# A change to a kernel

A Trainium2 kernel in raw Bass. Each change is traced through the code before it is run; then its result is given, and at the end why.

## The inputs

The reference program's inputs, by name, type and shape:

~~~text
L0_attn_x_bld: float32 [2, 1024, 128]
L0_attn_Wq: float32 [128, 16, 64]
L0_attn_Wkv_down: float32 [128, 32]
L0_attn_Wk_up: float32 [32, 16, 64]
L0_attn_Wv_up: float32 [32, 16, 64]
L0_attn_Wout: float32 [16, 64, 128]
L0_ffn_base_W: float32 [128, 128]
L0_ffn_base_b: float32 [128]
L0_ffn_shared_A: float32 [16, 128]
L0_ffn_shared_B: float32 [128, 16]
L0_ffn_routed_A: float32 [6, 16, 128]
L0_ffn_routed_B: float32 [6, 128, 16]
L0_ffn_router_W: float32 [6, 128]
L0_ffn_router_b: float32 [6]
L0_c: float32 [2, 128]
L0_wmod: float32 [128, 768]
L1_attn_in_proj_w: float32 [384, 128]
L1_attn_in_proj_b: float32 [384]
L1_attn_out_w: float32 [128, 128]
L1_attn_out_b: float32 [128]
L1_ffn_norm_w: float32 [128]
L1_ffn_w_macro: float32 [4, 128]
L1_ffn_w_micro: float32 [4, 2, 128]
L1_ffn_w1: float32 [8, 256, 128]
L1_ffn_w2: float32 [8, 128, 256]
L1_c: float32 [2, 128]
L1_wmod: float32 [128, 768]
~~~

## The kernel

This version passes the check below. Parts that the changes do not touch are left out, as marked.

~~~python
from contextlib import ExitStack
import numpy as np
import concourse.bass as bass
from concourse import mybir
F32 = mybir.dt.float32
F16 = mybir.dt.float16
BF16 = mybir.dt.bfloat16
ALU = mybir.AluOpType
ACT = mybir.ActivationFunctionType
AX = mybir.AxisListType
P = 128
B, L, D = 2, 1024, 128
T = B * L
NT = T // P
CH = 512
NC = T // CH
H0, C0, HD0 = 16, 32, 64
GR = 4
NG = B * H0 // GR
QB = L // P
# ... lines 21 to 23 left out
NEG = -1e30
LN_EPS = 1e-5
TILES = [
# ... lines 27 to 32 left out
]
NTL = len(TILES)
# ... lines 35 to 57 stand in the diff
UNITS = 2 * NC * E1
HALF = 2 * E1
# ... lines 60 to 64 left out
LATER_Q = [(n // 2, n % 2) for n in range(2, 2 * NG)]
def fills_of(k):
    return list(range(sum(SHARE[:k]), sum(SHARE[:k + 1])))
def later_q_of(k):
    return LATER_Q[2 * k:2 * k + 2]
def program(nc, a, out):
    with ExitStack() as ctx:
        def sb(name, shape, dt=F32):
            return ctx.enter_context(nc.sbuf_tensor(name, shape, dt))
        def sem(name):
            return ctx.enter_context(nc.semaphore(name))
        bank = [ctx.enter_context(nc.psum_tensor(f"bank{i}", [P, CH], F32)) for i in range(2)]
        stT = ctx.enter_context(nc.psum_tensor("stT", [P, 2, 2 * CH], F32))
# ... lines 78 to 84 stand in the diff
        xT = sb("xT", [P, T])
        xc = sb("xc", [P, T])
        sq = sb("sq", [P, T])
        rstd = sb("rstd", [P, T])
        hT = sb("hT", [P, T])
# ... lines 90 to 92 left out
        mod = sb("mod", [P, 2, 6, B])
# ... lines 94 to 102 left out
        earlier = sb("earlier", [P, E0, E0])
# ... lines 104 to 115 left out
        spread = sb("spread", [104, E1, P], F16)
        attn = ExitStack()
        def sa(name, shape, dt=F32):
            return attn.enter_context(nc.sbuf_tensor(name, shape, dt))
        wqT = sa("wqT", [HD0, H0, D])
# ... lines 121 to 131 stand in the diff
        q_lo0 = sa("q_lo0", [P, NG // 2, L], F16)
        q_hi = [q_hi0[:], xc[:].bitcast(F16).rearrange("p (g t) -> p g t", t=L)]
# ... lines 134 to 144 stand in the diff
        attn.close()
        lg = sb("lg", [P, NT, 12])
# ... lines 147 to 153 left out
        wxT = sb("wxT", [NR, T])
# ... lines 155 to 167 left out
        w1h = sb("w1h", [P, 2, E1 * F1], F16)
        w2h = sb("w2h", [P, 2, E1 * F1], F16)
        xnh = sb("xnh", [P, 2, T], F16)
        cT16 = sb("cT16", [104, T], F16)
        hid = sb("hid", [P, HB, 2 * CH])
        hidh = sb("hidh", [P, HH, 2, 2 * CH], F16)
        S = {n: sem(n) for n in (
# ... lines 175 to 186 stand in the diff
            "small_loaded", "w12_loaded", "consts_b", "logits", "exp_in", "exp_out", "weights_ready",
            "wx_turned", "wxT_ready", "low_product", "low_ready", "ffn_product", "ffn_ready", "x_ffn",
            "prep", "bias_product", "k_product", "k_biased", "hwin_ready", "q_product", "v_product", "q_ready", "k_ready",
            "v_ready", "s_product", "max_ready",
            "sub_ready", "exp_ready", "p_turned", "pT_ready", "o_product", "inv_ready",
            "o_ready", "att_product", "att_ready", "x_att",
            "w_hi", "w_lo", "dchain", "pchain")}
        E = {n: sem("e_" + n) for n in (
            "xn", "xn_hi", "xn_lo", "logits", "exp_in", "exp_out", "weights_ready", "cw_turned", "c_hi", "c_lo", "pre", "act",
            "hid_w", "hid_hi", "hid_lo_even", "hid_lo_odd", "y", "cb", "z")}
        x_final = sem("x_final")
# ... lines 198 to 207 stand in the diff
            return NC * k + (2 if name == "h" and k == 3 else 0) + v
        def next_half(u):
            g = u // HALF + 1
            return (g // 2, g % 2, u % HALF) if 0 <= u and g < 4 else (0, 0, -1)
        def need(eng, s, v):
            if not isinstance(v, int) or v > 0:
                eng.wait_ge(s, v)
        def windows(eng, body):
            def slot(j):
                body(j, lambda d: (j - d, (j - d) % 2) if 0 <= j - d < NT else None)
# ... lines 218 to 224 left out
        def shifted_pieces(c):
            b, at = c // 2, (c % 2) * CH
# ... lines 227 to 239 left out
        def _(sp):
            for c in range(NC):
                sp.dma_start(x_rows[:, 4 * c:4 * c + 4, :], x_dram[:, 4 * c:4 * c + 4, :]).then_inc(x_loaded[c], 16)
                if c == 0:
                    sp.dma_start(cT[:, 0, :], a["c0T"]).then_inc(S["c_loaded"], 16)
                    sp.dma_start(cT[:, 1, :], a["c1T"]).then_inc(S["c_loaded"], 16)
                if c == 1:
                    sp.dma_start(wmod[:, 0, :], a["wmod0"]).then_inc(S["c_loaded"], 16)
                    sp.dma_start(wmod[:, 1, :], a["wmod1"]).then_inc(S["c_loaded"], 16)
            sp.dma_start(wqT[:], a["wqT"]).then_inc(S["w_attn_loaded"], 16)
# ... lines 250 to 278 stand in the diff
            for c in range(NC):
                sp.wait_ge(S["out_rows"], c + 1)
                sp.dma_start(out_dram[:, 4 * c:4 * c + 4, :], x_rows[:, 4 * c:4 * c + 4, :]).then_inc(S["stored"], 16)
            sp.wait_ge(S["stored"], 16 * NC)
        @block.gpsimd
        def _(pool):
            pool.memset(identf[:], 0.0).then_inc(S["ident_step"], 1)
            pool.wait_ge(S["ident_step"], 1)
            pool.affine_select(out=identf[:], in_=identf[:], compare_op=ALU.not_equal, fill=1.0, base=0,
                               pattern=[[-1, P]], channel_multiplier=1).then_inc(S["ident_step"], 1)
# ... lines 289 to 302 stand in the diff
            pool.memset(wv_eo[:], 0.0).then_inc(W["pchain"], 1)
            pool.memset(ones_eo[:], 1.0).then_inc(W["pchain"], 1)
            pool.wait_ge(W["pchain"], 5)
            pool.affine_select(out=earlier[:], in_=earlier[:], compare_op=ALU.is_ge, fill=0.0, base=-1,
                               pattern=[[1, E0], [-1, E0]], channel_multiplier=0).then_inc(W["pchain"], 1)
            pool.affine_select(out=head_of[:], in_=head_of[:], compare_op=ALU.is_ge, fill=0.0, base=0,
                               pattern=[[-HD1, NH]], channel_multiplier=1).then_inc(W["pchain"], 1)
            pool.affine_select(out=spread[:], in_=spread[:], compare_op=ALU.not_equal, fill=1.0, base=0,
                               pattern=[[-1, E1], [0, P]], channel_multiplier=1).then_inc(W["pchain"], 1)
            pool.affine_select(out=ones_eo[:], in_=ones_eo[:], compare_op=ALU.is_ge, fill=0.0, base=0,
                               pattern=[[-WIN, 2], [0, HD1]], channel_multiplier=1).then_inc(W["pchain"], 1)
            pool.wait_ge(W["pchain"], 9)
            pool.affine_select(out=head_of[:], in_=head_of[:], compare_op=ALU.is_ge, fill=0.0, base=HD1 - 1,
                               pattern=[[HD1, NH]], channel_multiplier=-1).then_inc(W["pchain"], 1)
            pool.affine_select(out=spread[:], in_=spread[:], compare_op=ALU.not_equal, fill=1.0, base=-96,
                               pattern=[[-1, E1], [0, P]], channel_multiplier=1).then_inc(W["pchain"], 1)
            pool.affine_select(out=ones_eo[:], in_=ones_eo[:], compare_op=ALU.is_ge, fill=0.0, base=WIN - 1,
                               pattern=[[WIN, 2], [0, HD1]], channel_multiplier=-1).then_inc(W["pchain"], 1)
            pool.wait_ge(W["small_loaded"], 16 * 12)
# ... lines 322 to 359 stand in the diff
            pool.wait_ge(N["h"], norm_count(2, "h", h2_count))
            pool.wait_ge(W["k_biased"], NC)
            def window(j, stage):
                if stage(2):
                    i, q = stage(2)
                    need(pool, W["v_product"], i - 1)
                    pool.sem_inc(S["pool_passed"], 1)
                    pool.tensor_copy(hwin[:, q, :], hT[:, bass.ds(i * P, P)]).then_inc(W["hwin_ready"], 1)
                if stage(0):
                    i, q = stage(0)
                    need(pool, W["s_product"], i - 1)
                    pool.sem_inc(S["pool_passed"], 1)
# ... lines 372 to 383 left out
        def _(pe):
            mm = pe.matmul
# ... lines 386 to 398 left out
            def norm(k, x_ready, centre):
# ... lines 400 to 405 left out
                def var(c):
# ... lines 407 to 409 left out
                    mm(quad[2 + c % 2], mean_w[:], sq[:, c * CH:(c + 1) * CH], start=True, stop=True)\
                        .then_inc(N["var"], 1)
                for i in range(NC + 1):
                    if i < NC and centre:
                        mean(i)
# ... lines 415 to 421 stand in the diff
            pe.wait_ge(S["qk_ready"], 1)
            def latents(c):
                pe.wait_ge(N["h"], norm_count(0, "h", c + 1))
# ... lines 425 to 431 stand in the diff
                b = g // GR
                if n < 2:
                    pe.wait_ge(N["h"], norm_count(0, "h", c + 1))
                if n == 2:
                    pe.wait_ge(S["lat_ready"], NC)
                    pe.wait_ge(S["lat_top"], NC)
                if n >= 4:
                    pe.wait_ge(S["q_staged"], n - 3)
                mm(q_bank(n), qk[:, (g % GR) * P:(g % GR + 1) * P],
                   hT[:, b * L + c * CH:b * L + (c + 1) * CH], start=True, stop=True).then_inc(S["q_product"], 1)
            pe.wait_ge(N["ln"], norm_count(0, "ln", NC))
            queries(0, 0)
            queries(0, 1)
            for c in range(NC):
                latents(c)
            for i in range(NT):
                m = mm(bankY[:, i * C0:(i + 1) * C0], hT[:, i * P:(i + 1) * P], wkv[:, 0, :], start=True, stop=True)
            m.then_inc(S["latO_product"], 1)
            for g in range(H0 // GR):
                for j in range(GR):
                    h = GR * g + j
# ... lines 453 to 561 stand in the diff
            for i in range(NT):
                if i % 4 == 0:
                    pe.wait_ge(N["h"], norm_count(1, "h", i // 4 + 1))
                m = mm(bank[0][:, i * E0:(i + 1) * E0], hT[:, i * P:(i + 1) * P], rw[:], start=True, stop=True)
            m.then_inc(W["logits"], 1)
            lowb, outb = (bank[1], bankY), (bankM, bank[0])
            def low(c):
                if c >= 2:
                    pe.wait_ge(W["low_ready"], c - 1)
                mm(lowb[c % 2][0:NR, :], downT[:], hT[:, c * CH:(c + 1) * CH], start=True, stop=True)\
# ... lines 572 to 672 left out
            def logits(k, h):
                pe.wait_ge(E["xn"], NC * k + 2 * h + 2)
                need(pe, E["c_lo"], NC * k + 2 * h)
                for i in range(NT // 2):
                    at = (NT // 2 * h + i) * P
# ... lines 678 to 693 left out
            def first_product(u):
# ... lines 695 to 699 left out
                for f in range(2):
                    at = e * F1 + f * P
# ... lines 702 to 712 left out
            def second_product(u):
# ... lines 714 to 719 left out
                for n, (f, wp, hp) in enumerate([(f, *p) for f in range(2) for p in ((0, 0), (0, 1), (1, 0))]):
                    at = (2 * e + f) * P
# ... lines 722 to 764 left out
        def _(act):
            A = nc.scalar.activation
# ... lines 767 to 769 left out
            for c in range(NC):
                act.wait_ge(S["x_turned"], c + 1)
                A(xT[:, c * CH:(c + 1) * CH], quad[c], ACT.Copy).then_inc(S["xT_ready"], 1)
            def norm(k, eps, centre):
                for i in range(NC + 1):
                    if i < NC:
                        cs = slice(i * CH, (i + 1) * CH)
                        act.wait_ge(N["centred"], norm_count(k, "centred", i + 1))
                        A(sq[:, cs], xc[:, cs], ACT.Square).then_inc(N["squared"], 1)
                    if i >= 1:
                        cs = slice((i - 1) * CH, i * CH)
                        act.wait_ge(N["var"], norm_count(k, "var", i))
                        A(rstd[:, cs], quad[2 + (i - 1) % 2], ACT.Ln, bias=epsc[:, eps:eps + 1]).then_inc(N["ln"], 1)
                        act.wait_ge(N["ln"], norm_count(k, "ln", i))
                        A(rstd[:, cs], rstd[:, cs], ACT.Exp, scale=-0.5).then_inc(N["rstd"], 1)
            norm(0, 0, True)
            act.wait_ge(S["qk_product"], 1)
            A(qk[:], bank[0][:], ACT.Copy, scale=HD0 ** -0.5).then_inc(S["qk_ready"], 1)
# ... lines 788 to 794 stand in the diff
                act.wait_ge(S["q_product"], n + 1)
                A(q_hi[g // GR][:, g % GR, c * CH:(c + 1) * CH], q_bank(n), ACT.Copy).then_inc(S["q_hi_ready"], 1)
                if n >= 2:
                    need(act, S["q_lo_later"], n - 3)
                    A(q_stage[n % 2], q_bank(n), ACT.Copy).then_inc(S["q_staged"], 1)
            queries(0, 0)
# ... lines 801 to 854 stand in the diff
            act.wait_ge(W["w12_loaded"], 32)
            for dst, src in ((w1h, w1), (w2h, w2)):
                A(dst[:, 0, :], src[:], ACT.Copy, scale=UP).then_inc(W["w_hi"], 1)
            for c in range(NC):
                act.wait_ge(W["wx_turned"], c + 1)
                A(wxT[:, c * CH:(c + 1) * CH], quad[c][0:NR, :], ACT.Copy).then_inc(W["wxT_ready"], 1)
            outb = (bankM, bank[0])
            for c in range(NC):
# ... lines 863 to 865 left out
                A(ffn[:, c % 2, :], outb[c % 2][:], ACT.Identity, bias=bb[:]).then_inc(W["ffn_ready"], 1)
# ... lines 867 to 994 left out
        def _(dve):
# ... lines 996 to 1038 left out
            def latents(c):
                cs = slice(c * CH, (c + 1) * CH)
                dve.wait_ge(S["lat_hi"], c + 1)
                V.tensor_tensor(lat[64:96, cs], bank[c % 2][64:96, :], lat_hi[64:96, cs], ALU.subtract)\
                    .then_inc(S["lat_ready"], 1)
            def queries(g, c):
                n = 2 * g + c
                dve.wait_ge(S["q_hi_ready"], n + 1)
                cs = slice(c * CH, (c + 1) * CH)
                V.tensor_tensor(q_lo[g // GR][:, g % GR, cs], q_bank(n), q_hi[g // GR][:, g % GR, cs],
                                ALU.subtract).then_inc(S["q_lo_ready"], 1)
            queries(0, 0)
            queries(0, 1)
            for c in range(NC):
                latents(c)
            dve.wait_ge(S["vo_product"], 1)
# ... lines 1055 to 1106 stand in the diff
                ins.then_inc(W["dchain"], 1)
                dve.wait_ge(W["dchain"], chain2[0])
            def softmax_in(x, k):
                g, n = x.shape[2], x.shape[3]
                m = st[:, k, :, 0:g]
                then(V.tensor_reduce(m, x, AX.X, ALU.max))
                then(V.tensor_tensor(x, x, m.unsqueeze(3).broadcast_to([P, NT, g, n]), ALU.subtract))
# ... lines 1114 to 1230 left out
            HT = NT // 2
            lgh, prh = lg[:, 0:HT], pr[:, 0:HT]
            macro, micro = prh[:, :, 0:NGR], prh[:, :, NGR:12].rearrange("p t (g e) -> p t g e", e=2)
            stm, stu, best, den, first = st[:, 0, 0:HT, 0:1], st[:, 1, 0:HT], st[:, 2, 0:HT], st[:, 3, 0:HT], \
# ... lines 1235 to 1324 left out
            for u in range(UNITS):
                k, h, s = next_half(u - 1)
                at = u - 1
# ... lines 1328 to 1378 left out
~~~

## The check

Each version is built for the chip and then run in the instruction-level simulator with its race detector on. The run must end, and the outputs must be finite and agree with the reference within bounds. A version can fail by a data race, a semaphore race, a deadlock, NaN or inf, wrong values, a read of memory that it has not written, or a refusal by the build. The simulator fills memory that was never written with NaN and refuses most reads of bytes that still belong to an earlier tile.

## Change 1, to the kernel above

~~~diff
--- before.py
+++ after.py
@@ -35,23 +35,19 @@
 MASKED = {0: 0, 1: 1, 4: 2, 5: 3}
 SUB = 2 * NTL
 CHUNK_END = {1: 0, 5: 1}
-ROW_BLOCKS = [(7, 0, 2), (7, 3), (6, 1, 2), (6, 0, 3), (1, 4, 4), (5, 5)]
-assert sorted(i for step in ROW_BLOCKS for i in step) == [i for i in range(QB) for x in range(2)]
-def row_units():
-    units, share = [], []
-    for pair in range(GR // 2):
-        heads = [2 * pair] * QB
-        for step in ROW_BLOCKS:
-            for i in step:
-                units.append((heads[i], i))
-                heads[i] += 1
-            share.append(len(step))
-    return units, share
-UNITS_A, SHARE = row_units()
-NU = len(UNITS_A)
-NUH = NU * 2 // GR
-HEAD_FIRST = {j: min(n for n, u in enumerate(UNITS_A) if u[0] == j) for j in range(GR)}
-TURN_AT = (NTL, 1)
+BURSTS = [(6, 1), (5, 1), (6, 0), (7, 0), (7, 1), (4, 1), (1, 0), (2, 0), (3, 0), (4, 0), (5, 0), (0, 0)]
+NB = len(BURSTS)
+assert sorted(BURSTS) == [(i, h) for i in range(QB) for h in range(1 + (i >= 4))]
+PRE, EXTRA = NB + 2, (1, 3, 7, 9)
+STEPS = SUB * NG
+PROJECT = 6
+def bursts_of(t):
+    first = PRE + t + sum(x < t for x in EXTRA)
+    return [m for m in range(first, first + 1 + (t in EXTRA)) if m < NB * NG]
+def turn_of(t):
+    return next((m // NB for m in bursts_of(t - 1) if m % NB == NB - 1), None) if t else None
+def project_of(t):
+    return t // SUB - 1 if t % SUB == PROJECT and t >= SUB else None
 Q_LOTS = [(0, 1), (1, 2), (2, GR), (GR, NG)]
 FFN_NORMS = [(n, c) for ns, h in (((3, 4), 0), ((3, 4), 1), ((5,), 0), ((5,), 1)) for n in ns
              for c in (2 * h, 2 * h + 1)]
@@ -78,7 +74,11 @@
         bankY = ctx.enter_context(nc.psum_tensor("bankY", [P, CH], F32))
         bankM = ctx.enter_context(nc.psum_tensor("bankM", [P, CH], F32))
         quad = [stT[:, i // 2, (i % 2) * CH:(i % 2 + 1) * CH] for i in range(4)]
+        heads_max = stT[:].rearrange("p a (b t) -> p (a b) t", t=CH)
+        values_bank = (bankY, bankM)
         identf = sb("identf", [P, P])
+        identb = sb("identb", [P, P], BF16)
+        maskb = sb("maskb", [P, P], BF16)
         mean_w = sb("mean_w", [P, P])
         epsc = sb("epsc", [P, 2])
         x_rows = sb("x_rows", [P, NT, P])
@@ -121,11 +121,10 @@
         wkT = sa("wkT", [HD0, H0, C0])
         wvT = sa("wvT", [HD0, H0, C0])
         wo = sa("wo", [HD0, H0, D])
-        wkv = sa("wkv", [P, 3, C0])
+        wkv = sa("wkv", [P, GR, C0])
         qk = sa("qk", [P, H0 * C0])
         vo = sa("vo", [P, H0 // GR, D])
-        lat_hi = sa("lat_hi", [3 * C0, T], F16)
-        maskw = sa("maskw", [P, L], BF16)
+        lat_hi = sa("lat_hi", [P, T], F16)
         lat = sa("lat", [97, T], F16)
         latO = sa("latO", [P, NT, 2 * C0])
         q_hi0 = sa("q_hi0", [P, NG // 2, L], F16)
@@ -134,11 +133,11 @@
         q_lo = [q_lo0[:], sq[:].bitcast(F16).rearrange("p (g t) -> p g t", t=L)]
         q_st = sa("q_st", [97, B * H0, L], F16)
         probs = sa("probs", [P, 2, 2, 2 * CH])
+        part_max = sa("part_max", [P, 2, GR, QB])
         row_max = sa("row_max", [P, GR * QB])
-        neg_max = sa("neg_max", [2 * QB, 2, P], F16)
+        neg_max = sa("neg_max", [GR * QB, P], F16)
         y_raw = x_rows[:, 0:NT // 2, :].rearrange("p (c n) d -> p c (n d)", c=2)
         ln_sum = x_rows[:, NT // 2:NT, :].rearrange("p (c n) d -> p c (n d)", c=2)
-        y_part = rstd[:, 0:2 * CH].rearrange("p (v t) -> p v t", v=2)
         q_stage = [probs[:, r, 0, 0:CH] for r in range(2)]
         inv_sum = sa("inv_sum", [P, 2, CH])
         y_n = sa("y_n", [P, 2, CH])
@@ -175,12 +174,10 @@
             "c_loaded", "w_attn_loaded", "ident_step", "consts", "csil_step", "silu_ready", "mod_product",
             "gate_step", "x_turned", "xT_ready", "qk_product", "qk_ready", "vo_product", "vo_ready", "lat_product",
             "lat_hi", "lat_top", "lat_ready", "latO_product", "latO_ready", "q_product", "q_hi_ready", "q_lo_ready", "q_staged", "q_lo_later",
-            "scores_ready", "max_taken", "max_turned", "neg_max_ready",
-            "st_ready", "exp_done", "masked", "pv_done", "ln_done", "y_copied", "y_moved", "inv_ready", "y_n_ready",
+            "scores_ready", "max_taken", "row_max_ready", "max_turned", "max_placed", "neg_max_ready",
+            "st_ready", "exp_done", "masked", "pv_done", "ln_done", "y_moved", "inv_ready", "y_n_ready",
             "pool_passed", "proj_done", "x_updated", "out_turned", "out_rows", "stored")}
         x_loaded = [sem(f"x_loaded{c}") for c in range(NC)]
-        max_placed = [sem(f"max_placed{pair}") for pair in range(2)]
-        q_first = [sem(f"q_first{j}") for j in range(GR)]
         q_placed = [sem(f"q_placed{i}") for i in range(len(Q_LOTS))]
         N = {n: sem("n_" + n) for n in ("mean", "centred", "squared", "var", "ln", "rstd", "scaled", "h")}
         W = {n: sem("w_" + n) for n in (
@@ -198,10 +195,6 @@
         x_dram = a["x"].rearrange("b (n p) d -> p (b n) d", p=P)
         out_dram = out.rearrange("b (n p) d -> p (b n) d", p=P)
         block = ctx.enter_context(nc.Block())
-        def steps(eng, body):
-            for s in range(NG + 2):
-                at = [s - d for d in range(3)]
-                body(s, *(g // GR if 0 <= g < NG else None for g in at))
         def norm_count(k, name, v):
             if k >= 3 and name in ("squared", "var", "ln", "rstd"):
                 return NC * 3 + FFN_NORMS.index((k, v - 1)) + 1
@@ -250,29 +243,29 @@
             sp.dma_start(wkT[:], a["wkT"]).then_inc(S["w_attn_loaded"], 16)
             sp.dma_start(wvT[:], a["wvT"]).then_inc(S["w_attn_loaded"], 16)
             sp.dma_start(wo[:], a["wo"]).then_inc(S["w_attn_loaded"], 16)
-            for r in range(3):
+            for r in range(GR):
                 sp.dma_start(wkv[:, r, :], a["wkv"]).then_inc(S["w_attn_loaded"], 16)
             for dst, name in ((bwT, "bwT"), (downT, "downT"), (up, "up"), (rw, "rw"), (bb, "bb"), (wqkv, "wqkv"),
                               (bqkv, "bqkv"), (owT, "owT"), (ob, "ob"), (nw, "nw"), (wrT, "wrT")):
                 sp.dma_start(dst[:], a[name]).then_inc(W["small_loaded"], 16)
             sp.dma_start(rb[:], a["rb"].partition_broadcast(P)).then_inc(W["small_loaded"], 16)
-            for lot, (g0, g1) in enumerate(Q_LOTS):
+            def place_queries(lot):
+                g0, g1 = Q_LOTS[lot]
                 sp.wait_ge(S["q_hi_ready"], 2 * g1)
                 sp.wait_ge(*((S["q_lo_later"], 2 * g1 - 2) if lot else (S["q_lo_ready"], 2)))
                 bq, g2, g3 = g0 // GR, g0 % GR, g0 % GR + g1 - g0
                 for j in range(GR):
                     for row, src in ((0, q_hi), (C0, q_lo), (2 * C0, q_hi)):
                         sp.dma_start(q_st[row:row + C0, GR * g0 + j:GR * g1:GR, :],
-                                     src[bq][C0 * j:C0 * j + C0, g2:g3, :])\
-                            .then_inc(q_placed[lot] if lot else q_first[j], 16)
-            def body(s, bm, be, bp):
-                for pair, g, there in ((1, s - 1, be), (0, s, bm)):
-                    if there is not None:
-                        sp.wait_ge(S["neg_max_ready"], 2 * g + pair + 1)
-                        sp.dma_start(q_st[96:97, GR * g + 2 * pair:GR * g + 2 * pair + 2, :]
-                                     .rearrange("o j (i t) -> o (j i) t", t=P),
-                                     neg_max[:, pair, :]).then_inc(max_placed[pair], 16)
-            steps(sp, body)
+                                     src[bq][C0 * j:C0 * j + C0, g2:g3, :]).then_inc(q_placed[lot], 16)
+            place_queries(0)
+            place_queries(1)
+            for g in range(NG):
+                sp.wait_ge(S["neg_max_ready"], g + 1)
+                sp.dma_start(q_st[96:97, GR * g:GR * g + GR, :].rearrange("o j (i t) -> o (j i) t", t=P),
+                             neg_max[:]).then_inc(S["max_placed"], 16)
+                if g < 2:
+                    place_queries(2 + g)
             sp.wait_ge(S["x_updated"], 2 * NG)
             sp.dma_start(w1[:], a["w1"]).then_inc(W["w12_loaded"], 16)
             sp.dma_start(w2[:], a["w2"]).then_inc(W["w12_loaded"], 16)
@@ -289,14 +282,18 @@
             pool.memset(mean_w[:], 1.0 / D).then_inc(S["ident_step"], 1)
             pool.memset(epsc[:, 0:1], LN_EPS).then_inc(S["ident_step"], 1)
             pool.memset(epsc[:, 1:2], 1e-6).then_inc(S["ident_step"], 1)
-            pool.memset(maskw[:], 0.0).then_inc(S["consts"], 1)
-            pool.wait_ge(S["consts"], 1)
-            pool.affine_select(out=maskw[:, L - P:L], in_=maskw[:, L - P:L], compare_op=ALU.is_ge, fill=NEG, base=0,
+            pool.memset(maskb[:], 0.0).then_inc(S["consts"], 1)
+            pool.memset(identb[:], 0.0).then_inc(S["consts"], 1)
+            pool.wait_ge(S["consts"], 2)
+            pool.affine_select(out=identb[:], in_=identb[:], compare_op=ALU.not_equal, fill=1.0, base=0,
                                pattern=[[-1, P]], channel_multiplier=1).then_inc(S["consts"], 1)
-            pool.wait_ge(S["consts"], 2)
+            pool.affine_select(out=maskb[:], in_=maskb[:], compare_op=ALU.is_ge, fill=NEG, base=0,
+                               pattern=[[-1, P]], channel_multiplier=1).then_inc(S["consts"], 1)
+            pool.wait_ge(S["consts"], 4)
             pool.memset(lat[96:97, :], 1.0).then_inc(S["consts"], 1)
-            pool.wait_ge(S["consts"], 3)
+            pool.wait_ge(S["consts"], 5)
             pool.memset(latO[:, :, C0:2 * C0], 1.0).then_inc(S["consts"], 1)
+            pool.memset(part_max[:], -3e38).then_inc(S["consts"], 1)
             pool.memset(earlier[:], 1.0).then_inc(W["pchain"], 1)
             pool.memset(head_of[:], 1.0).then_inc(W["pchain"], 1)
             pool.memset(spread[:], 0.0).then_inc(W["pchain"], 1)
@@ -322,38 +319,38 @@
             wv = wqkv[:, 2 * D:3 * D].rearrange("p (n e k) -> p n e k", e=2, k=HD1)
             for e in range(2):
                 pool.tensor_copy(wv_eo[:, e, :, e * HD1:(e + 1) * HD1], wv[:, :, e, :]).then_inc(W["pchain"], 1)
-            def body(s, bm, be, bp):
-                def normalise(c, g):
-                    pool.wait_ge(S["inv_ready"], 2 * g + c + 1)
-                    pool.wait_ge(S["y_moved"], 4 * g + 3 + c)
-                    if g > 0:
-                        pool.wait_ge(S["proj_done"], 2 * (g - 1) + c + 1)
-                    pool.tensor_tensor(y_n[:, c, :], y_raw[:, c, :], inv_sum[:, c, :], ALU.mult)\
-                        .then_inc(S["y_n_ready"], 1)
-                for k in range(SUB):
-                    if s == 0:
-                        for g, c in later_q_of(k):
-                            n, cs = 2 * g + c, slice(c * CH, (c + 1) * CH)
-                            pool.wait_ge(S["q_staged"], n - 1)
-                            pool.tensor_tensor(q_lo[g // GR][:, g % GR, cs], q_stage[n % 2],
-                                               q_hi[g // GR][:, g % GR, cs], ALU.subtract)\
-                                .then_inc(S["q_lo_later"], 1)
-                    t = k % NTL
-                    if be is not None and t in MASKED:
-                        n = SUB * (s - 1) + k
-                        second = TILES[t][1][1][2]
-                        for x in range(2):
-                            pool.wait_ge(S["exp_done"], 4 * n + 3 + x)
-                            pool.sem_inc(S["pool_passed"], 1)
-                            tri = probs[:, k % 2, x, 0:2 * second].rearrange("p (u q) -> p u q", u=2)[:, :, 0:P]
-                            pool.affine_select(out=tri, in_=tri, compare_op=ALU.is_ge, fill=0.0, base=0,
-                                               pattern=[[0, 2], [1, P]], channel_multiplier=-1)\
-                                .then_inc(S["masked"], 1)
-                    if k == 0 and bp is not None:
-                        normalise(1, s - 2)
-                    if be is not None and k == NTL + 3:
-                        normalise(0, s - 1)
-            steps(pool, body)
+            def later_low(g, c):
+                n, cs = 2 * g + c, slice(c * CH, (c + 1) * CH)
+                pool.wait_ge(S["q_staged"], n - 1)
+                pool.tensor_tensor(q_lo[g // GR][:, g % GR, cs], q_stage[n % 2], q_hi[g // GR][:, g % GR, cs],
+                                   ALU.subtract).then_inc(S["q_lo_later"], 1)
+            def normalise(c, g):
+                pool.wait_ge(S["inv_ready"], 2 * g + c + 1)
+                pool.wait_ge(S["y_moved"], 4 * g + 3 + c)
+                if g > 0:
+                    pool.wait_ge(S["proj_done"], 2 * (g - 1) + c + 1)
+                pool.tensor_tensor(y_n[:, c, :], y_raw[:, c, :], inv_sum[:, c, :], ALU.mult)\
+                    .then_inc(S["y_n_ready"], 1)
+            def mask(t):
+                second = TILES[t % NTL][1][1][2]
+                for x in range(2):
+                    pool.wait_ge(S["exp_done"], 4 * t + 3 + x)
+                    pool.sem_inc(S["pool_passed"], 1)
+                    tri = probs[:, t % 2, x, 0:2 * second].rearrange("p (u q) -> p u q", u=2)[:, :, 0:P]
+                    pool.affine_select(out=tri, in_=tri, compare_op=ALU.is_ge, fill=0.0, base=0,
+                                       pattern=[[0, 2], [1, P]], channel_multiplier=-1)\
+                        .then_inc(S["masked"], 1)
+            for g, c in LATER_Q:
+                later_low(g, c)
+            for t in range(STEPS):
+                g, k = t // SUB, t % SUB
+                if k == 3 and g > 0:
+                    normalise(1, g - 1)
+                if k == 11:
+                    normalise(0, g)
+                if k % NTL in MASKED:
+                    mask(t)
+            normalise(1, NG - 1)
             pool.wait_ge(S["x_updated"], 2 * NG)
             pool.memset(wx[:, :, 0:R0], 1.0).then_inc(W["consts_b"], 1)
             pool.memset(cT16[0:96, :], 0.0).then_inc(W["consts_b"], 1)
@@ -415,7 +412,7 @@
                     if i >= 1:
                         var(i - 1)
             norm(0, lambda e, c: e.wait_ge(S["xT_ready"], c + 1), True)
-            pe.wait_ge(S["w_attn_loaded"], 16 * 7)
+            pe.wait_ge(S["w_attn_loaded"], 16 * 8)
             for h in range(H0):
                 m = mm(bank[0][:, h * C0:(h + 1) * C0], wqT[:, h, :], wkT[:, h, :], start=True, stop=True)
             m.then_inc(S["qk_product"], 1)
@@ -425,7 +422,7 @@
                 if c >= 2:
                     pe.wait_ge(S["lat_ready"], c - 1)
                     pe.wait_ge(S["lat_top"], c - 1)
-                mm(bank[c % 2][0:96, :], wkv[:].rearrange("p r c -> p (r c)"), hT[:, c * CH:(c + 1) * CH],
+                mm(bank[c % 2][:], wkv[:].rearrange("p r c -> p (r c)"), hT[:, c * CH:(c + 1) * CH],
                    start=True, stop=True).then_inc(S["lat_product"], 1)
             def queries(g, c):
                 n = 2 * g + c
@@ -453,109 +450,108 @@
                     m = mm(bankM[C0 * j:C0 * j + C0, g * D:(g + 1) * D], wvT[:, h, :], wo[:, h, :],
                            start=True, stop=True)
             m.then_inc(S["vo_product"], 1)
-            def body(s, bm, be, bp):
-                def fill(f):
-                    j, i = UNITS_A[f]
-                    n = NU * s + f
-                    if n < 2:
-                        if n == 0:
-                            pe.wait_ge(S["lat_ready"], NC)
-                            pe.wait_ge(S["lat_top"], NC)
-                    else:
-                        pe.wait_ge(S["max_taken"], n - 1)
-                    if s == 0 and f == HEAD_FIRST[j]:
-                        pe.wait_ge(q_first[j], 16 * 3)
-                    width = (i + 1) * P
-                    for k0 in range(0, width, CH):
-                        k1 = min(width, k0 + CH)
-                        m = mm(stT[:, n % 2, k0:k1], q_st[0:3 * C0, GR * s + j, i * P:(i + 1) * P],
-                               lat[0:3 * C0, bm * L + k0:bm * L + k1], start=True, stop=True)
-                    m.then_inc(S["scores_ready"], 1)
-                def turn_max(pair, g):
-                    pe.wait_ge(S["max_taken"], NU * g + NUH * (pair + 1))
-                    if g > 0 or pair > 0:
-                        pe.wait_ge(S["neg_max_ready"], 2 * g + pair)
-                    else:
-                        pe.wait_ge(S["vo_ready"], 1)
-                    if pair == 0 and bp is not None:
-                        pe.wait_ge(S["x_updated"], 2 * (s - 1))
-                    pe.transpose(bankM[0:2 * QB, 0:P], row_max[:, 2 * QB * pair:2 * QB * (pair + 1)], identf[:])\
-                        .then_inc(S["max_turned"], 1)
-                def scores_t(k, part):
-                    n = SUB * (s - 1) + k
-                    c, segs = TILES[k % NTL]
-                    if k % NTL == 0 and part == 0:
-                        pe.wait_ge(max_placed[k // NTL], 16 * s)
-                    kb, q0, at = segs[part]
+            def burst(m):
+                g, (i, half) = m // NB, BURSTS[m % NB]
+                bq, diag = g // GR, i // 4 == half
+                if m % NB == 0:
+                    pe.wait_ge(S["q_hi_ready"], 2 * g + 2)
+                if m == 0:
+                    pe.wait_ge(S["lat_hi"], NC)
+                    pe.wait_ge(S["q_lo_ready"], 2)
+                    pe.wait_ge(S["consts"], 7)
+                else:
+                    pe.wait_ge(S["max_taken"], m)
+                k0 = half * CH
+                width = min(CH, (i + 1) * P - k0)
+                for j in range(GR):
+                    r = slice(C0 * j, C0 * j + C0)
+                    last = mm(quad[j][:, 0:width], q_hi[bq][r, g % GR, i * P:(i + 1) * P],
+                              lat_hi[r, bq * L + k0:bq * L + k0 + width], start=True, stop=not diag)
+                if diag:
+                    for j in range(GR):
+                        last = mm(quad[j][:, width - P:width], identb[:], maskb[:], start=False, stop=True)
+                last.then_inc(S["scores_ready"], 1)
+            def turn_max(g):
+                pe.wait_ge(S["row_max_ready"], g + 1)
+                pe.transpose(quad[2][0:GR * QB, 0:P], row_max[:], identf[:]).then_inc(S["max_turned"], 1)
+            def project(g):
+                for c in range(2):
+                    pe.wait_ge(S["y_n_ready"], 2 * g + c + 1)
+                    mm(quad[c], vo[:, g % GR, :], y_n[:, c, :], start=True, stop=True).then_inc(S["proj_done"], 1)
+            def scores_t(t, part):
+                g, k = t // SUB, t % SUB
+                bq = g // GR
+                c, segs = TILES[k % NTL]
+                if k == 0 and part == 0:
+                    lot = next(i for i, (g0, g1) in enumerate(Q_LOTS) if g0 <= g < g1)
+                    pe.wait_ge(q_placed[lot], 16 * 3 * GR)
+                    pe.wait_ge(S["max_placed"], 16 * (g + 1))
+                kb, q0, at = segs[part]
+                for x in range(2):
+                    e = 4 * t + 2 * part + x
+                    if e >= 2:
+                        pe.wait_ge(S["exp_done"], e - 1)
+                    h = GR * g + 2 * (k // NTL) + x
+                    mm(bank[x][:, 0:CH - q0], lat[0:97, bq * L + kb * P:bq * L + (kb + 1) * P],
+                       q_st[0:97, h, c * CH + q0:(c + 1) * CH], start=True, stop=True).then_inc(S["st_ready"], 1)
+            def values(t, part):
+                g, k = t // SUB, t % SUB
+                bq, pair = g // GR, k // NTL
+                c, segs = TILES[k % NTL]
+                v = 4 * g + 2 * pair + c
+                if k % NTL in MASKED:
+                    if part == 0:
+                        pe.wait_ge(S["masked"], 16 * g + 8 * pair + 2 * MASKED[k % NTL] + 2)
+                else:
+                    pe.wait_ge(S["exp_done"], 4 * t + 2 * part + 2)
+                if part == 0 and segs[0][0] == 0 and v >= 2:
+                    pe.wait_ge(S["ln_done"], v - 1)
+                    pe.wait_ge(S["y_moved"], v - 1)
+                kb, q0, at = segs[part]
+                for o, rows in ((0, 2 * C0 * pair), (C0, 2 * C0 * (1 - pair))):
                     for x in range(2):
-                        e = 4 * n + 2 * part + x
-                        if e >= 2:
-                            pe.wait_ge(S["exp_done"], e - 1)
-                        h = GR * (s - 1) + 2 * (k // NTL) + x
-                        mm(bank[x][:, 0:CH - q0], lat[0:97, be * L + kb * P:be * L + (kb + 1) * P],
-                           q_st[0:97, h, c * CH + q0:(c + 1) * CH], start=True, stop=True)\
-                            .then_inc(S["st_ready"], 1)
-                def values(k, g, bg, part):
-                    n = SUB * g + k
-                    c, segs = TILES[k % NTL]
-                    t = k % NTL
-                    if t in MASKED:
-                        if part == 0:
-                            pe.wait_ge(S["masked"], 16 * g + 8 * (k // NTL) + 2 * MASKED[t] + 2)
-                    else:
-                        pe.wait_ge(S["exp_done"], 4 * n + 2 * part + 2)
-                    if part == 0 and segs[0][0] == 0:
-                        v = 4 * g + 2 * (k // NTL) + c
-                        if v > 0:
-                            pe.wait_ge(S["y_copied"], v)
-                    kb, q0, at = segs[part]
-                    for o, rows in ((0, 2 * C0 * (k // NTL)), (C0, 2 * C0 * (1 - k // NTL))):
-                        for x in range(2):
-                            r = rows + C0 * x
-                            m = mm(bankY[r:r + C0, q0:CH], latO[:, bg * QB + kb, o:o + C0],
-                                   probs[:, k % 2, x, at:at + CH - q0], start=(kb == 0), stop=(kb == 4 * c + 3))
-                    if part == 1:
-                        m.then_inc(S["pv_done"], 1)
-                def project(c):
-                    pe.wait_ge(S["y_n_ready"], 2 * (s - 2) + c + 1)
-                    if c == 0:
-                        if be is not None:
-                            pe.wait_ge(S["neg_max_ready"], 2 * s)
-                    else:
-                        pe.wait_ge(S["x_updated"], 2 * (s - 2) + 1)
-                    mm(bankM[:, :], vo[:, (s - 2) % GR, :], y_n[:, c, :], start=True, stop=True).then_inc(S["proj_done"], 1)
-                if bm is not None and s > 0:
-                    lot = next(i for i, (g0, g1) in enumerate(Q_LOTS) if g0 <= s < g1)
-                    pe.wait_ge(q_placed[lot], 16 * 3 * GR)
-                if s == 1:
-                    pe.wait_ge(S["consts"], 4)
-                    pe.wait_ge(S["q_staged"], 2 * NG - 2)
-                    pe.wait_ge(S["latO_ready"], 1)
-                at = 0
-                for k in range(SUB if bm is not None or be is not None else 5):
-                    before = (k - 1, s - 1, be) if k else (SUB - 1, s - 2, bp)
-                    if before[2] is None:
-                        before = None
-                    fl = list(range(at, at + SHARE[k])) if bm is not None else []
-                    at += SHARE[k]
-                    for part in range(2):
-                        if be is not None:
-                            scores_t(k, part)
-                        if part == 0:
-                            for pair, g, there in ((0, s, bm), (1, s - 1, be)):
-                                if there is not None and k == TURN_AT[pair]:
-                                    turn_max(pair, g)
-                        if fl:
-                            fill(fl.pop(0))
-                        if before:
-                            values(*before, part)
-                        if s == 0 and part < len(later_q_of(k)):
-                            queries(*later_q_of(k)[part])
-                    for f in fl:
-                        fill(f)
-                    if bp is not None and k in (2, 4):
-                        project(k // 2 - 1)
-            steps(pe, body)
+                        r = rows + C0 * x
+                        m = mm(values_bank[v % 2][r:r + C0, q0:CH], latO[:, bq * QB + kb, o:o + C0],
+                               probs[:, t % 2, x, at:at + CH - q0], start=(kb == 0), stop=(kb == 4 * c + 3))
+                if part == 1:
+                    m.then_inc(S["pv_done"], 1)
+            for m in range(PRE):
+                burst(m)
+                for q in later_q_of(m):
+                    queries(*q)
+                if m == NB - 1:
+                    turn_max(0)
+                    pe.wait_ge(S["neg_max_ready"], 1)
+            pe.wait_ge(S["q_staged"], 2 * NG - 2)
+            pe.wait_ge(S["lat_ready"], NC)
+            pe.wait_ge(S["latO_ready"], 1)
+            pe.wait_ge(S["vo_ready"], 1)
+            for t in range(STEPS + 1):
+                turned, projected = turn_of(t), project_of(t)
+                todo = bursts_of(t)
+                if t < STEPS:
+                    scores_t(t, 0)
+                if t > 0:
+                    values(t - 1, 0)
+                if turned is not None:
+                    turn_max(turned)
+                if projected is not None:
+                    if turned is None:
+                        pe.wait_ge(S["max_taken"], min(NB * NG, todo[0] if todo else NB * NG))
+                    project(projected)
+                if turned is None and projected is None and todo:
+                    burst(todo.pop(0))
+                if t < STEPS:
+                    scores_t(t, 1)
+                if t > 0:
+                    values(t - 1, 1)
+                if turned is not None:
+                    pe.wait_ge(S["neg_max_ready"], turned + 1)
+                if projected is not None:
+                    pe.wait_ge(S["x_updated"], 2 * projected + 2)
+                for m in todo:
+                    burst(m)
+            project(NG - 1)
             pe.wait_ge(S["x_updated"], 2 * NG)
             norm(1, lambda e, c: None, True)
             pe.wait_ge(W["small_loaded"], 16 * 12)
@@ -788,7 +784,7 @@
             def latents(c):
                 act.wait_ge(S["lat_product"], c + 1)
                 cs = slice(c * CH, (c + 1) * CH)
-                A(lat_hi[2 * C0:3 * C0, cs], bank[c % 2][2 * C0:3 * C0, :], ACT.Copy).then_inc(S["lat_hi"], 1)
+                A(lat_hi[:, cs], bank[c % 2][:], ACT.Copy).then_inc(S["lat_hi"], 1)
                 A(lat[0:2 * C0, cs], bank[c % 2][0:2 * C0, :], ACT.Copy).then_inc(S["lat_top"], 1)
             def queries(g, c):
                 n = 2 * g + c
@@ -801,54 +797,51 @@
             queries(0, 1)
             for c in range(NC):
                 latents(c)
-            def body(s, bm, be, bp):
-                if s == 1:
-                    act.wait_ge(S["q_lo_later"], 2 * NG - 2)
-                def exps(k):
-                    n = SUB * (s - 1) + k
-                    c, segs = TILES[k % NTL]
-                    if n >= 2:
-                        act.wait_ge(S["pv_done"], n - 1)
-                    for part, (kb, q0, at) in enumerate(segs):
-                        for x in range(2):
-                            act.wait_ge(S["st_ready"], 4 * n + 2 * part + x + 1)
-                            A(probs[:, k % 2, x, at:at + CH - q0], bank[x][:, 0:CH - q0], ACT.Exp)\
-                                .then_inc(S["exp_done"], 1)
-                def logs(pair, c, g):
-                    act.wait_ge(S["y_copied"], 4 * g + 2 * pair + c + 1)
-                    if pair == 0 and g > 0:
-                        act.wait_ge(S["y_n_ready"], 2 * (g - 1) + c + 1)
-                    here, there = (slice(2 * C0 * p, 2 * C0 * p + 2 * C0) for p in (pair, 1 - pair))
-                    A(ln_sum[here, c, :], y_part[there, c, :], ACT.Ln).then_inc(S["ln_done"], 1)
-                    A(y_raw[here, c, :], y_part[here, c, :], ACT.Copy).then_inc(S["y_moved"], 1)
-                    if pair == 1:
-                        act.wait_ge(S["ln_done"], 4 * g + 3 + c)
-                        if g > 0:
-                            act.wait_ge(S["y_n_ready"], 2 * (g - 1) + c + 1)
-                        A(inv_sum[:, c, :], ln_sum[:, c, :], ACT.Exp, scale=-1.0).then_inc(S["inv_ready"], 1)
-                for k in range(SUB):
-                    if be is not None:
-                        exps(k)
-                    if k == 0 and bp is not None:
-                        logs(1, 1, s - 2)
-                    if be is not None:
-                        if k == 2:
-                            logs(0, 0, s - 1)
-                        if k == NTL:
-                            logs(0, 1, s - 1)
-                        if k == NTL + 2:
-                            logs(1, 0, s - 1)
-                    if s == 0:
-                        for q in later_q_of(k):
-                            queries(*q)
-                    for pair, g, there in ((0, s, bm), (1, s - 1, be)):
-                        if there is not None and k == TURN_AT[pair]:
-                            act.wait_ge(S["max_turned"], 2 * g + pair + 1)
-                            if g > 0:
-                                act.wait_ge(max_placed[pair], 16 * g)
-                            A(neg_max[:, pair, :], bankM[0:2 * QB, 0:P], ACT.Copy, scale=-1.0)\
-                                .then_inc(S["neg_max_ready"], 1)
-            steps(act, body)
+            def exps(t, part):
+                kb, q0, at = TILES[t % NTL][1][part]
+                if part == 0 and t >= 2:
+                    act.wait_ge(S["pv_done"], t - 1)
+                for x in range(2):
+                    act.wait_ge(S["st_ready"], 4 * t + 2 * part + x + 1)
+                    A(probs[:, t % 2, x, at:at + CH - q0], bank[x][:, 0:CH - q0], ACT.Exp).then_inc(S["exp_done"], 1)
+            def log_sum(g, pair, c):
+                v = 4 * g + 2 * pair + c
+                act.wait_ge(S["pv_done"], SUB * g + NTL * pair + (2 if c == 0 else NTL))
+                if pair == 0 and g > 0:
+                    act.wait_ge(S["y_n_ready"], 2 * (g - 1) + c + 1)
+                here, there = (slice(2 * C0 * p, 2 * C0 * p + 2 * C0) for p in (pair, 1 - pair))
+                A(ln_sum[here, c, :], values_bank[v % 2][there, :], ACT.Ln).then_inc(S["ln_done"], 1)
+            def move_y(g, pair, c):
+                v = 4 * g + 2 * pair + c
+                here = slice(2 * C0 * pair, 2 * C0 * pair + 2 * C0)
+                A(y_raw[here, c, :], values_bank[v % 2][here, :], ACT.Copy).then_inc(S["y_moved"], 1)
+                if pair == 1:
+                    act.wait_ge(S["ln_done"], 4 * g + 3 + c)
+                    A(inv_sum[:, c, :], ln_sum[:, c, :], ACT.Exp, scale=-1.0).then_inc(S["inv_ready"], 1)
+            def negate_max(g):
+                act.wait_ge(S["max_turned"], g + 1)
+                if g > 0:
+                    act.wait_ge(S["max_placed"], 16 * g)
+                A(neg_max[:], quad[2][0:GR * QB, 0:P], ACT.Copy, scale=-1.0).then_inc(S["neg_max_ready"], 1)
+            for q in LATER_Q:
+                queries(*q)
+            negate_max(0)
+            act.wait_ge(S["q_lo_later"], 2 * NG - 2)
+            for t in range(STEPS):
+                g, k = t // SUB, t % SUB
+                done = {1: (g - 1, 1, 1), 3: (g, 0, 0), 7: (g, 0, 1), 9: (g, 1, 0)}.get(k)
+                if done and done[0] < 0:
+                    done = None
+                exps(t, 0)
+                if turn_of(t) is not None:
+                    negate_max(turn_of(t))
+                if done:
+                    log_sum(*done)
+                exps(t, 1)
+                if done:
+                    move_y(*done)
+            log_sum(NG - 1, 1, 1)
+            move_y(NG - 1, 1, 1)
             norm(1, 0, True)
             act.wait_ge(W["exp_in"], 1)
             A(pr[:, :, 0:E0], lg[:, :, 0:E0], ACT.Exp).then_inc(W["exp_out"], 1)
@@ -1055,52 +1048,34 @@
             V.tensor_copy(vo[:].rearrange("p g d -> p (g d)"), bankM[:]).then_inc(S["vo_ready"], 1)
             dve.wait_ge(S["latO_product"], 1)
             V.tensor_copy(latO[:, :, 0:C0], bankY[:].rearrange("p (n c) -> p n c", c=C0)).then_inc(S["latO_ready"], 1)
-            dve.wait_ge(S["consts"], 2)
-            def body(s, bm, be, bp):
-                def take(f):
-                    j, i = UNITS_A[f]
-                    n = NU * s + f
-                    width = (i + 1) * P
-                    pair = j // 2
-                    if f % NUH == 0 and s > 0:
-                        dve.wait_ge(S["max_turned"], 2 * s - 1 + pair)
-                    dve.wait_ge(S["scores_ready"], n + 1)
-                    V.tensor_tensor_reduce(out=stT[:, n % 2, 0:width], in0=stT[:, n % 2, 0:width],
-                                           in1=maskw[:, L - width:L], scale=1.0, scalar=-3e38, op0=ALU.add,
-                                           op1=ALU.max, accum_out=row_max[:, j * QB + i:j * QB + i + 1])\
-                        .then_inc(S["max_taken"], 1)
-                def copy_y(pair, c, g):
-                    v = 4 * g + 2 * pair + c
-                    dve.wait_ge(S["pv_done"], SUB * g + NTL * pair + (2 if c == 0 else NTL))
-                    if v >= 2:
-                        dve.wait_ge(S["ln_done"], v - 1)
-                        dve.wait_ge(S["y_moved"], v - 1)
-                    V.tensor_copy(y_part[:, c, :], bankY[:, :]).then_inc(S["y_copied"], 1)
-                def update(c):
-                    dve.wait_ge(S["proj_done"], 2 * (s - 2) + c + 1)
-                    cs = slice(bp * L + c * CH, bp * L + (c + 1) * CH)
-                    V.scalar_tensor_tensor(out=xT[:, cs], in0=bankM[:, :], scalar=mod[:, 0, 2, bp:bp + 1],
-                                           in1=xT[:, cs], op0=ALU.mult, op1=ALU.add).then_inc(S["x_updated"], 1)
-                at = 0
-                for k in range(SUB):
-                    fl = list(range(at, at + SHARE[k])) if bm is not None else []
-                    at += SHARE[k]
-                    for f in fl[:2]:
-                        take(f)
-                    if k == 0 and bp is not None:
-                        copy_y(1, 1, s - 2)
-                    if be is not None:
-                        if k == 2:
-                            copy_y(0, 0, s - 1)
-                        if k == NTL:
-                            copy_y(0, 1, s - 1)
-                        if k == NTL + 2:
-                            copy_y(1, 0, s - 1)
-                    for f in fl[2:]:
-                        take(f)
-                    if bp is not None and k in (2, 4):
-                        update(k // 2 - 1)
-            steps(dve, body)
+            dve.wait_ge(S["consts"], 7)
+            def take(m):
+                g, (i, half) = m // NB, BURSTS[m % NB]
+                width = min(CH, (i + 1) * P - half * CH)
+                dve.wait_ge(S["scores_ready"], m + 1)
+                V.tensor_reduce(part_max[:, half, :, i:i + 1], heads_max[:, :, 0:width], AX.X, ALU.max)\
+                    .then_inc(S["max_taken"], 1)
+                if m % NB == NB - 1:
+                    dve.wait_ge(S["max_taken"], m + 1)
+                    if g > 0:
+                        dve.wait_ge(S["max_turned"], g)
+                    V.tensor_tensor(row_max[:].rearrange("p (j i) -> p j i", j=GR), part_max[:, 0], part_max[:, 1],
+                                    ALU.max).then_inc(S["row_max_ready"], 1)
+            def update(g):
+                b = g // GR
+                for c in range(2):
+                    dve.wait_ge(S["proj_done"], 2 * g + c + 1)
+                    cs = slice(b * L + c * CH, b * L + (c + 1) * CH)
+                    V.scalar_tensor_tensor(out=xT[:, cs], in0=quad[c], scalar=mod[:, 0, 2, b:b + 1], in1=xT[:, cs],
+                                           op0=ALU.mult, op1=ALU.add).then_inc(S["x_updated"], 1)
+            for m in range(PRE):
+                take(m)
+            for t in range(STEPS):
+                if project_of(t) is not None:
+                    update(project_of(t))
+                for m in bursts_of(t):
+                    take(m)
+            update(NG - 1)
             chain2 = [0]
             def then(ins):
                 chain2[0] += 1
~~~

### Trace

1. The hunks, in order.
- Constants: ROW_BLOCKS and row_units are replaced by BURSTS, NB, PRE, EXTRA, STEPS, bursts_of, turn_of and project_of.
- PSUM views: heads_max is a view of stT, and values_bank = (bankY, bankM). SBUF gains identb and maskb.
- wkv goes to 4 copies and lat_hi to 128 rows. maskw and y_part go, part_max comes, and neg_max becomes [32, P].
- Semaphores: row_max_ready and max_placed are added. y_copied, q_first and the max_placed list are removed.
- SP: place_queries and one neg_max DMA per group.
- Pool: consts runs to 7. later_low runs in a loop of its own; normalise and mask are then written as a flat loop.
- PE: the w_attn_loaded wait is 16*8 and the latent product has 128 rows. burst, turn_max, project, scores_t and values run in a flat loop.
- ACT: lat_hi is copied whole; exps now takes one part at a time; log_sum, move_y and negate_max are new.
- DVE: take is a tensor_reduce over four banks, a row_max merge follows, and update is rewritten.

2. Space. maskw frees 2048 bytes per partition and neg_max frees 256. The additions are identb 256, maskb 256, part_max 2*4*8*4 = 256 and wkv 128. lat_hi keeps its row length. The total falls, so space closes.

3. Loads and constants. Four weight loads plus GR = 4 wkv copies give 8, matching `16 * 8`. For consts, two memsets, two selects, the lat row, the latO ones and part_max make 7. PE waits `S["consts"], 7` in burst(0), and DVE waits for 7 before take. identb, maskb, lat row 96 and latO's ones are therefore all written before their reads. part_max for half 1 with i < 4 keeps -3e38, and half 0 always supplies a real maximum. This closes.

4. Burst arithmetic. The four products use row groups 0, 32, 64 and 96 and write four different banks. Each opens with start=True. On the diagonal, identb.T @ maskb is added at columns width-128:width with start=False. The first product set the written bits there, so the mask adds. For (6,1), width = min(512, 896-512) = 384, and the mask lands on 256:384, key block 6, as wanted. take reads [P, 4, 384] into [P, 4, 1]. This closes.

5. Startup. Does PE block before group 0? later_q_of(0..6) issues all 14 later queries. n = 4 needs q_staged >= 1, which ACT gives after n = 2. ACT at n = 4 needs q_lo_later >= 1, and Pool's first later_low gives it once q_staged reaches 1. After burst 11, turn_max(0) waits row_max_ready >= 1, and no later burst has been issued. PE then waits neg_max_ready >= 1 before burst 12. ACT reaches negate_max(0) after its queries, whose PE products are already issued. This closes.

6. SP and placement. Lots 0 and 1 precede the group 0 maxima. Lot 2 follows g = 0 and lot 3 follows g = 1. Each lot receives 12 DMAs of 16, and PE waits for 192. For max_placed, ACT waits 16*g before rewriting neg_max, so only one such DMA is in flight and intermediate counts cannot mislead. This closes.

7. Value banks. v = 0 uses bankY and v = 1 uses bankM. v = 2 needs ln_done and y_moved >= 1, which ACT gives at t = 3, well before PE's tile 6. v = 5 starts with tile 14 at PE t = 15 and needs 4, which ACT gives at t = 13. vo_ready and latO_ready precede the first use. For the last group, log_sum(7,1,1) waits pv_done 96, and the loop runs to STEPS so that values(95) is issued. This closes.

8. Normalise and project. Pool at k = 11 waits inv_ready 2g+1, which comes from ACT at k = 9. At k = 3 it waits inv_ready 2g, from ACT at k = 1. project(0) comes at t = 18 and needs y_n_ready 2, which Pool gives at its t = 15. No cycle is found.

9. The burst schedule by hand. With `first = PRE + t + sum(x < t for x in EXTRA)`:
- t = 0: 14
- t = 1: 15, 16
- t = 2: 17
- t = 3: 18, 19
- t = 4: 20
- t = 5: 21
- t = 6: 22
- t = 7: first = 14+7+2 = 23, and 7 is in EXTRA, so 23, 24
- t = 8: 25
- t = 9: 26, 27
- from t = 10: 18+t, ending with 95 at t = 77.

Every burst from 14 to 95 appears once, and DVE uses the same order.

10. Turns. 23 % 12 = 11, so turn_of(8) = 1. 35 comes alone at t = 17, so turn_of(18) = 2. 47 comes alone at t = 29. 95 comes alone at t = 77, so turn_of(78) = 7. Is every burst consumed before a turn writes quad[2]? At t = 18, row_max_ready >= 3 follows take(35) and nothing newer is in stT. The project at t = 18 then uses quad[0] and quad[1] safely. Where no turn coincides, as at t = 90, PE waits max_taken 96. These cases close.

11. The t = 7 case differs. PE pops burst(23) after values(6, 0). At the end of the step, `for m in todo: burst(m)` issues burst(24), the first burst of group 2. It waits max_taken >= 24, so take(23) is finished. Its four products fill columns 0:384 of all four quads.

12. At t = 8 PE runs scores_t(8, 0), values(7, 0) and then turn_max(1): `pe.wait_ge(S["row_max_ready"], g + 1)`, value 2, then a transpose into quad[2][0:32, 0:128]. On DVE the second row_max_ready comes from the merge inside take(23). take(24) comes after that merge, when `for m in bursts_of(t)` moves from 23 to 24. The wait therefore says nothing about take(24).

13. Could another wait order it? take(24) raises max_taken to 25. The first PE wait for 25 is in burst(25), which is in t = 8's todo and is issued after the transpose. scores_t(8, 0) waits exp_done 31 and 32, and values(7, 0) waits exp_done 30. ACT's exps wait st_ready and pv_done, neither of which DVE increments. Pool's masks wait exp_done, and its later_low work is over. x_updated is first raised by update(0) at t = 18. No path leads from take(24) to the transpose.

14. The bytes overlap. take(24) reads heads_max[:, :, 0:384], including quad[2], partitions 0:32, columns 0:128. The transpose writes exactly those. The PSUM page of the Trainium skill says that a TensorE write and a VectorE read of one bank and quadrant at the same time are a collision, and that guarding is by bank and quadrant. If the transpose wins, it also puts row maxima where group 2's scores of head 2 stood. That is a later, timing-dependent effect.

15. Weighing. Launch, startup, placement, value banks and projection close. The fault is the unordered pair at t = 8, present on every schedule as a missing edge. It needs no particular timing for a detector that follows ordering, although the exponentials between may give take(24) time to finish. The forecast is a data race between the transpose of turn_max(1) and the reduce of burst 24.

Verdict before the run: it fails with a data race (chance of passing: 6 in 100).

### Result

The version failed with a data race.

~~~text
PsumBankConflict: PSUM bank conflict (core 0): DVE READ(stT) and the earlier PE WRITE(stT) both use PSUM bank 4, partitions 0-31, and nothing orders them: the earlier instruction is PE instruction #368 and engine DVE is only synchronized with PE instructions through #361.
Prior Instruction I-1355 :  PE Matmult wait:S[row_max_ready]>=2 out=[dt.float32@stT_set+1024:[[2048, 32], [1, 128]]] in=[dt.float32@identf_set:[[128, 128], [1, 128]], dt.float32@row_max_set:[[32, 128], [1, 32]]] start_tensor_calc=True stop_tensor_calc=True is_transpose=True tile_size=(128, 32) tile_position=(0, 0)  update:S[max_turned]++1
Current Instruction I-7148 : DVE TensorReduce wait:S[scores_ready]>=25 out=[dt.float32@part_max_set+38:[[64, 128], [8, 4]]] in=[dt.float32@stT_set:[[2048, 128], [512, 4], [1, 384]]] op=AluOpType.max axis=AxisListType.X  update:S[max_taken]++1
~~~

## Trying a fix

Steps 11 to 14 found this fault. The message's transpose waiting `row_max_ready` 2 is `turn_max(1)`; the reduce waiting `scores_ready` 25 is `take(24)`, meeting in bank 4, partitions 0-31. The transpose needs a preceding PE wait covering every issued burst: `max_taken` 25 here.

~~~diff
--- before.py
+++ after.py
@@ -535,4 +535,5 @@
                     values(t - 1, 0)
                 if turned is not None:
+                    pe.wait_ge(S["max_taken"], todo[0] if todo else NB * NG)
                     turn_max(turned)
                 if projected is not None:
~~~

At t = 8 `todo` is [25], so the transpose follows take(24), whose burst is already issued and whose preceding merge needs only `max_turned` 1. At t = 18, 30 and later the wait asks for 36, 48 and so on; at t = 78 it asks for 96. DVE reaches each count before its next update, so no cycle appears. Space is unchanged. The risk left is a second fault later in the loop that the race hid. Chance of passing: 87 in 100.

The patched version failed with a data race.

~~~text
RaceCondition: Single-core race (core 0)
WRITE(part_max) without proper synchronization with prior op READ(part_max) which is DVE instruction #62, but this WRITE is only synchronized with DVE instructions through #61.
Prior Instruction I-7153 : DVE TensorTensor wait:S[max_turned]>=1 out=[dt.float32@row_max_set:[[32, 128], [1, 32]]] in=[dt.float32@part_max_set:[[64, 128], [1, 32]], dt.float32@part_max_set+32:[[64, 128], [1, 32]]] op=AluOpType.max  update:S[row_max_ready]++1
Current Instruction I-7155 : DVE TensorReduce wait:S[scores_ready]>=25 out=[dt.float32@part_max_set+38:[[64, 128], [8, 4]]] in=[dt.float32@stT_set:[[2048, 128], [512, 4], [1, 384]]] op=AluOpType.max axis=AxisListType.X  update:S[max_taken]++1
~~~

### A second try, on top of the first

The first fault is gone: the bank conflict no longer shows, and a second one that it hid now does. The prior instruction, DVE #62, waits `max_turned` 1 and reads both halves of `part_max`: it is the merge inside `take(23)`. The current one, `take(24)`, waits `scores_ready` 25 and writes `part_max`. It is synchronized only through #61, by the `max_taken` wait ahead of the merge; issue order alone does not satisfy the check. The change's new merge raises `row_max_ready`, but DVE never waits on it, and burst 24 is issued before PE does. At the first boundary burst 12 follows `turn_max(0)`, which supplies that order. A DVE wait for `row_max_ready` at `g + 1` right after the merge supplies it at every group.

~~~diff
--- before.py
+++ after.py
@@ -1063,4 +1063,5 @@
                     V.tensor_tensor(row_max[:].rearrange("p (j i) -> p j i", j=GR), part_max[:, 0], part_max[:, 1],
                                     ALU.max).then_inc(S["row_max_ready"], 1)
+                    dve.wait_ge(S["row_max_ready"], g + 1)
             def update(g):
                 b = g // GR
~~~

The merge of group g raises `row_max_ready` to exactly g + 1, so the new wait depends only on DVE's own earlier instruction and adds no cycle. Every take of the next group then follows the merge's reads. The other reused buffers traced by hand, `ln_sum`, `inv_sum`, `y_n`, `xT` and `neg_max`, have a wait on the previous reader. A third hidden fault, or a value error beyond the printed parts, remains the risk. Chance of passing: 84 in 100.

The patched version passed the check.

Both waits are confirmed by the simulator; the patched version was not run on a chip. The first cures the bank conflict. The second orders a write behind a read on one engine, as the check demands; no run shows that issue order alone would fail on a chip. Burst 24 is still issued early, but the transpose now waits for take(24), and take(24) for the merge. The first wait was run without the second and met the second fault; the second was not run without the first.

## Why change 1 failed

The deciding rule is the PSUM page's in the Trainium skill: two engines on one bank and quadrant must be ordered. Before the change `turn_max` wrote `bankM`, outside `stT`, so a fill issued ahead shared no bank with the transpose. On a chip an overlap raises the collision error, and an early transpose overwrites scores of head 2. How often that happens is not run.

The second fault has its own rule: the check wants a later compute write ordered behind a compute read of the same bytes by a semaphore wait or a chain of waits, on one engine too, where an explicit drain also serves. Before the change there was no merge: each `take` wrote `row_max` directly, and its only reader was the transpose, which DVE waited for through `max_turned`.

The trace in hindsight. The forecast was right for the first fault, and by the true cause. Steps 11 to 13 decided it. A false detail is in step 13, "`values(7, 0)` waits exp_done 30": 7 % 6 = 1 is in `MASKED`, so it waits `masked` >= 8 + 2 + 2 = 12, and Pool raises that after exp_done 31 and 32. DVE raises none of these, so the finding stands. Step 11 is also wrong in "so take(23) is finished": its reduce raises `max_taken` to 24 before the merge, so burst 24's wait does not cover the merge. The trace missed the second fault: step 12 places take(24) after the merge, but does not ask what orders its write of `part_max` behind the merge's read. The patched version passes with both edges in place. Step 7's tile starts rest partly on `TILES`, whose lines are left out; `CHUNK_END` supports them.

To carry over. When a software-pipelined schedule issues work ahead and a bank is lent to another use at a group boundary, list which burst was last issued before each turn and check that the wait covers that burst, not just the last one of the finished group. Do the same for each buffer that the early compute work writes: the write must be ordered behind the last reader by a wait or a chain of waits, even on the same engine, where an explicit drain also serves.
